# Moving the broadcast row maximum from SBUF into a PSUM score bank, with rearranged tail banks and extra waits on the tensor engine

A Trainium2 kernel in raw Bass, reviewed for correctness before it was run.

## The reference

~~~python
import numpy as np
import jax
import jax.numpy as jnp
def _softmax(x, axis=-1):
    return jax.nn.softmax(x, axis=axis)
def _gelu(x):
    return jax.nn.gelu(x, approximate=True)
def _silu(x):
    return jax.nn.silu(x)
def _sigmoid(x):
    return jax.nn.sigmoid(x)
def _layernorm(x, axis=-1, eps=1e-05):
    m = jnp.mean(x, axis=axis, keepdims=True)
    v = jnp.var(x, axis=axis, keepdims=True)
    return (x - m) / jnp.sqrt(v + eps)
def _scatter_add(tgt, idx, src, axis=0):
    return tgt.at[idx].add(src)
def _segment_sum(src, seg, n):
    return jax.ops.segment_sum(src, seg, n)
kernel_name = 'mk_xattn_seq_d1_seqx_r4_bc1146'
def setup_inputs(seed: int=0):
    np.random.seed(seed)
    _w = jnp.asarray
    def _rec_inputs():
        import jax
        import jax.numpy as jnp
        _rk = jax.random.key(seed)
        x = -0.0003929 + 0.9999 * jax.random.normal(jax.random.fold_in(_rk, 1), (32, 112, 512), jnp.float32)
        _lenS = 112 - jax.random.randint(jax.random.fold_in(_rk, 7), (32,), 0, max(1, 112 // 4) + 1, jnp.int32)
        _lenS2 = 375 - jax.random.randint(jax.random.fold_in(_rk, 8), (32,), 0, max(1, 375 // 4) + 1, jnp.int32)
        _ctx_2048P = jax.random.normal(jax.random.fold_in(_rk, 11), (32, 16, 512), jnp.float32)
        _ctx_2048c = jax.random.dirichlet(jax.random.fold_in(_rk, 511), 0.3 * jnp.ones((16,), jnp.float32), (32, 375))
        _ctx_2048t = jnp.einsum('bsk,bkd->bsd', _ctx_2048c, _ctx_2048P)
        _ctx_2048t = _ctx_2048t * jax.lax.rsqrt(jnp.mean(jnp.square(_ctx_2048t)) + 1e-12) * 0.953939
        ctx_2048 = -8.57375e-05 + 0.999917 * (_ctx_2048t + 0.3 * jax.random.normal(jax.random.fold_in(_rk, 611), (32, 375, 512), jnp.float32))
        _validS = jnp.arange(112)[None, :] < _lenS[:, None]
        _validS2 = jnp.arange(375)[None, :] < _lenS2[:, None]
        _causal = jnp.tril(jnp.ones((112, 112), dtype=bool))
        mask_BxS2_bf1 = jnp.ones((32, 375), dtype=bool)
        return (x, ctx_2048, mask_BxS2_bf1)
    x, ctx_2048, mask_BxS2_bf1 = _rec_inputs()
    def _L0_xattn_setup():
        import jax, jax.numpy as jnp
        import numpy as np
        HIDDEN = 512
        HEADS = 16
        HEAD_DIM = HIDDEN // HEADS
        LN_EPS = 1e-05
        GATE_INIT = 0.5
        def _layer_norm(x, gamma, beta):
            mu = jnp.mean(x, axis=-1, keepdims=True)
            var = jnp.mean(jnp.square(x - mu), axis=-1, keepdims=True)
            return (x - mu) * jax.lax.rsqrt(var + LN_EPS) * gamma + beta
        key = jax.random.key(seed)
        ks = jax.random.split(key, 8)
        B, T_TEXT, T_AUDIO = (4, 512, 375)
        s = 0.02
        return {'hidden_states': jax.random.normal(ks[0], (B, T_TEXT, HIDDEN), jnp.float32), 'audio_kv': jax.random.normal(ks[1], (B, T_AUDIO, HIDDEN), jnp.float32), 'audio_attention_mask': jnp.ones((B, T_AUDIO), dtype=bool), 'Wq': jax.random.normal(ks[2], (HIDDEN, HIDDEN), jnp.float32) * s, 'Wk': jax.random.normal(ks[3], (HIDDEN, HIDDEN), jnp.float32) * s, 'Wv': jax.random.normal(ks[4], (HIDDEN, HIDDEN), jnp.float32) * s, 'Wo': jax.random.normal(ks[5], (HIDDEN, HIDDEN), jnp.float32) * s, 'ln_gamma': jnp.ones((HIDDEN,), jnp.float32), 'ln_beta': jnp.zeros((HIDDEN,), jnp.float32), 'gate': jnp.array([GATE_INIT], jnp.float32)}
    _L0_xattn_all = _L0_xattn_setup()
    _L0_xattn_in = {k: v for k, v in _L0_xattn_all.items() if k in ('Wq', 'Wk', 'Wv', 'Wo', 'ln_gamma', 'ln_beta', 'gate')}
    del _L0_xattn_all
    return {'x': x, 'ctx_2048': ctx_2048, 'mask_BxS2_bf1': mask_BxS2_bf1, 'L0_xattn_Wq': _L0_xattn_in['Wq'], 'L0_xattn_Wk': _L0_xattn_in['Wk'], 'L0_xattn_Wv': _L0_xattn_in['Wv'], 'L0_xattn_Wo': _L0_xattn_in['Wo'], 'L0_xattn_ln_gamma': _L0_xattn_in['ln_gamma'], 'L0_xattn_ln_beta': _L0_xattn_in['ln_beta'], 'L0_xattn_gate': _L0_xattn_in['gate']}
def reference(x, ctx_2048, mask_BxS2_bf1, L0_xattn_Wq, L0_xattn_Wk, L0_xattn_Wv, L0_xattn_Wo, L0_xattn_ln_gamma, L0_xattn_ln_beta, L0_xattn_gate):
    import jax
    import jax.numpy as jnp
    def _L0_xattn_ref(hidden_states, audio_kv, audio_attention_mask, Wq, Wk, Wv, Wo, ln_gamma, ln_beta, gate):
        import jax, jax.numpy as jnp
        import numpy as np
        HIDDEN = 512
        HEADS = 16
        HEAD_DIM = HIDDEN // HEADS
        LN_EPS = 1e-05
        GATE_INIT = 0.5
        def _layer_norm(x, gamma, beta):
            mu = jnp.mean(x, axis=-1, keepdims=True)
            var = jnp.mean(jnp.square(x - mu), axis=-1, keepdims=True)
            return (x - mu) * jax.lax.rsqrt(var + LN_EPS) * gamma + beta
        B, Tt, D = hidden_states.shape
        Ta = audio_kv.shape[1]
        scale = HEAD_DIM ** (-0.5)
        a = _layer_norm(audio_kv, ln_gamma, ln_beta)
        Q = (hidden_states @ Wq.T).reshape(B, Tt, HEADS, HEAD_DIM).transpose(0, 2, 1, 3)
        K = (a @ Wk.T).reshape(B, Ta, HEADS, HEAD_DIM).transpose(0, 2, 1, 3)
        V = (a @ Wv.T).reshape(B, Ta, HEADS, HEAD_DIM).transpose(0, 2, 1, 3)
        scores = jnp.einsum('bhtd,bhsd->bhts', Q, K) * scale
        mask = audio_attention_mask[:, None, None, :]
        scores = jnp.where(mask, scores, jnp.float32(-jnp.inf))
        attn = jax.nn.softmax(scores, axis=-1)
        out = jnp.einsum('bhts,bhsd->bhtd', attn, V)
        out = out.transpose(0, 2, 1, 3).reshape(B, Tt, D)
        out = out @ Wo.T
        return hidden_states + jnp.tanh(gate) * out
    x = _L0_xattn_ref(x, ctx_2048, mask_BxS2_bf1, L0_xattn_Wq, L0_xattn_Wk, L0_xattn_Wv, L0_xattn_Wo, L0_xattn_ln_gamma, L0_xattn_ln_beta, L0_xattn_gate)
    return x
_drawn_inputs = setup_inputs
def setup_inputs(seed=0):
    import zlib
    import numpy as np
    out = dict(_drawn_inputs(seed))
    spreads = {'L0_xattn_ln_gamma': (1.0, 0.6), 'L0_xattn_ln_beta': (0.0, 0.8)}
    factors = {'L0_xattn_Wq': 8.0, 'L0_xattn_Wk': 8.0}
    for name, (base, spread) in spreads.items():
        noise = np.random.default_rng([zlib.crc32(name.encode()), seed]).standard_normal(out[name].shape)
        drawn = base * np.exp(spread * noise) if base else spread * noise
        out[name] = jnp.asarray(drawn.astype(out[name].dtype))
    for name, factor in factors.items():
        out[name] = (out[name] * factor).astype(out[name].dtype)
    return out
~~~

## The kernel before

This version passed the check below.

Parts that the change does not touch are left out, as marked.

~~~python
from contextlib import ExitStack
import concourse.bass as bass
from concourse import mybir
F32 = mybir.dt.float32
F32R = mybir.dt.float32r
U8 = mybir.dt.uint8
ALU = mybir.AluOpType
ACT = mybir.ActivationFunctionType
AX = mybir.AxisListType
B, T, S, D = 32, 112, 375, 512
HEADS, HD = 16, 32
KT = D // 128
HC = 128 // HD
ST, SP_ = 3, 125
SE = S + 1
GB = 4
GROUPS = B // GB
GN = GB * T
SLOTS = B * KT
PAIRS = SLOTS // 2
HT = HC * T
BLK = HT // 32
NB = 6
VB = 3
XB = 4
QB = 3
SCALE = float(HD) ** -0.5
EPS = 1e-5
LOWEST = -3e38
WARM_UP = 7
PASSES = ((0, 0), (0, 1), (1, 0))
def xattn(nc, xT, x, ctx, ctxT, mask, wqT, wkT, wvT, woT, gamma, beta, gate, out, row_max):
    es = ExitStack()
    with es:
        def sb(name, shape, dt=F32):
            return es.enter_context(nc.sbuf_tensor(name, shape, dt))
        def sem(name):
            return es.enter_context(nc.semaphore(name))
        w_kvo = [sb(f"w_{w}", [128, 2, KT, D], F32R) for w in "kvo"]
        wk, wv, wo = w_kvo
        WN = KT * D
        QN = KT * T
        STAGED = 2 * GB * QN
        shared_q = sb("shared_q", [128, STAGED + QB * QN + 4 * WN])
        staged = shared_q[:, 0:STAGED].rearrange("p (g b c t) -> p g b c t", g=2, b=GB, c=KT)
        qT = shared_q[:, STAGED:STAGED + QB * QN].rearrange("p (b c t) -> p b c t", b=QB, c=KT)
        raw0 = STAGED + QB * QN
        raw_k, raw_v, raw_o, raw_q = [
            shared_q[:, raw0 + i * WN:raw0 + (i + 1) * WN].rearrange("p (c n) -> p c n", c=KT)
            for i in (1, 2, 3, 0)]
        prob = shared_q[:, raw0:raw0 + NB * ST * HT].rearrange("p (q j n) -> p q j n", q=NB, j=ST)
        q_kept = nc.dram_tensor("q_kept", (GROUPS, 128, GB * QN), F32, kind="Internal").ap()
        XR = 4 * KT * GN
        shared_r = sb("shared_r", [128, XR], F32R)
        behind_r = nc.sbuf_base
        def cut_r(at, *shape):
# ... lines 57 to 67 left out
        x4 = [nc.alloc_sbuf_tensor_at("x4", [128, HC * ST * BLK], F32, offset=rest),
              sb("x4_odd", [128, HC * ST * BLK])]
        rmax = nc.alloc_sbuf_tensor_at("rmax", [128, 2, ST * BLK], F32,
                                       offset=rest + 4 * HC * ST * BLK)
        sizes = {"v": VB * ST * D, "pv": 8 * T, "den": 4 * T, "kT": 2 * SE, "sum": 2 * HT,
                 "free": 560}
        place, at = {}, 0
        for name, n in sizes.items():
            place[name] = at
            at += n
        shared_f = sb("shared_f", [128, at])
        f_at = nc.sbuf_base - 4 * at
        wq = nc.alloc_sbuf_tensor_at("wq", [128, 2, KT, D], F32R, offset=f_at)
        XRAW = 2 * WN
        def cut_f(name):
            return shared_f[:, place[name]:place[name] + sizes[name]]
        xraw = shared_f[:, XRAW:XRAW + 2 * KT * GN].rearrange("p (g c n) -> p g c n", g=2, c=KT)
        MASK = XRAW + 2 * KT * GN
        mask_f = shared_f[:, MASK:MASK + S]
        mask_u8 = nc.alloc_sbuf_tensor_at("mask_u8", [128, S], U8, offset=f_at + 4 * (MASK + S + 1))
        v_sb = cut_f("v").rearrange("p (b j n) -> p b j n", b=VB, j=ST)
        pv = cut_f("pv")
        den = cut_f("den")
        kT = cut_f("kT").rearrange("p (q s) -> p q s", q=2)
        psum = cut_f("sum").rearrange("p (q n) -> p q n", q=2)
        rows = sb("rows", [128, ST, D])
        cn = sb("cn", [128, 2 * KT, S])
        xy = sb("xy", [128, XB, D])
        gated = sb("gated", [128, D])
        gbo = sb("gbo", [128, D])
        mean_w = sb("mean_w", [128, 128])
        bv = sb("bv", [128, KT])
        ident = sb("ident", [128, 128])
        ones = sb("ones", [128, HD])
        maskT = sb("maskT", [128, ST, B])
        gam = sb("gam", [128, KT])
        bet = sb("bet", [128, KT])
        gat = sb("gat", [128, 1])
        stats = sb("stats", [128, ST, 6])
        mv = sb("mv", [128, 2, ST, 2])
        half = sb("half", [128, ST])
        vare = sb("vare", [128, ST])
        rs0 = sb("rs0", [128, ST])
        tmp = sb("tmp", [128, ST])
        rstd = sb("rstd", [128, 2, ST])
        top = sb("top", [128, BLK])
        dsum = sb("dsum", [128, BLK])
        rden = sb("rden", [128, BLK])
        spread = sb("spread", [128, HT])
        psum_all = es.enter_context(nc.psum_tensor("banks", [128, 8, 512], F32))
        bank = [psum_all[:, i, :] for i in range(8)]
        KB, VO = 6, 7
        last_bank = {2: (bank[2], bank[3]), 3: (bank[4], bank[5])}
        sum_k, sum_v, sum_b, part = gated, xy[:, 0, :], xy[:, 1, :], gbo
        mean_bank = {"k": bank[3], "v": bank[5]}
        bv_bank, bo_bank = bank[4][:, 0:KT], bank[5]
        ld_const = sem("ld_const")
        ld_w = {w: sem(f"ld_w{w}") for w in "kvo"}
        ld_wq = [sem(f"ld_wq{k}") for k in range(KT)]
        ld_x0 = [sem(f"ld_x0{k}") for k in range(KT)]
        ld_xT = [sem(f"ld_xT{i}") for i in range(2)]
        ld_rows = sem("ld_rows")
        ld_ctx = [sem(f"ld_ctx{i}") for i in range(2 * KT)]
        ld_x = [sem(f"ld_x{i}") for i in range(XB)]
        kept = [sem(f"kept{i}") for i in range(2)]
        ld_q = [sem(f"ld_q{i}") for i in range(QB)]
        ld_mask = sem("ld_mask")
        stored = [sem(f"stored{i}") for i in range(XB)]
        ident_done = sem("ident_done")
        ident_step = sem("ident_step")
        pad_done = sem("pad_done")
        wq_hi = sem("wq_hi")
        wq_done = sem("wq_done")
        x0_hi = sem("x0_hi")
        x0_done = sem("x0_done")
        xr_hi = sem("xr_hi")
        xr_done = sem("xr_done")
        w_hi = {w: sem(f"w_hi_{w}") for w in "kvo"}
        w_done = {w: sem(f"w_done_{w}") for w in "kvo"}
        mean_step = sem("mean_step")
        sum_ready = {w: sem(f"sum_ready_{w}") for w in "kv"}
        mean_mm = {w: sem(f"mean_mm_{w}") for w in "kv"}
        centred = {w: sem(f"centred_{w}") for w in "kv"}
        b_step = sem("b_step")
        b_ready = sem("b_ready")
        bv_mm = sem("bv_mm")
        bv_out = sem("bv_out")
        bo_ready = sem("bo_ready")
        bo_mm = sem("bo_mm")
        bo_out = sem("bo_out")
        q_mm = sem("q_mm")
        q_out = sem("q_out")
        gate_done = sem("gate_done")
        mask_f_done = sem("mask_f_done")
        mask_mm = sem("mask_mm")
# ... lines 163 to 183 left out
        spread_done = sem("spread_done")
        sub_done = sem("sub_done")
        exp_done = sem("exp_done")
        sum_half = sem("sum_half")
        sum_done = sem("sum_done")
        pv_mm = sem("pv_mm")
        pv_out = sem("pv_out")
        dsum_done = sem("dsum_done")
        rden_done = sem("rden_done")
        rspread_done = sem("rspread_done")
        o_norm = sem("o_norm")
        o_hi = sem("o_hi")
        o_done = sem("o_done")
# ... lines 197 to 209 left out
        wT = {"k": wkT, "v": wvT, "o": woT}
        def need(engine, s, value):
            if value > 0:
                engine.wait_ge(s, value)
        def q_bank(g, m):
            return bank[KT + (m + 2) % KT] if g else bank[m]
        def score_place(n, j):
            r = 3 * (n % 2) + j
# ... lines 218 to 234 left out
        def load_ctx(queue, m):
            need(queue, c_done, m - 2 * KT + 1)
            queue.dma_start(cn[:, m % (2 * KT), :], ctxT_v[m // KT, :, m % KT, :]) \
                .then_inc(ld_ctx[m % (2 * KT)], 16)
        def load_rows(queue, c):
            need(queue, stats_done, c)
            for part in (slice(0, 120), slice(120, SP_)):
                queue.dma_start(rows[part, :, :], rows_v[c, part, :, :]).then_inc(ld_rows, 16)
        @block.sync
        def _(sync):
# ... lines 245 to 250 left out
            def load_x(c):
                need(sync, stored[c % XB], c // XB * 16)
                sync.dma_start(xy[0:T, c % XB, :], x[c, :, :]).then_inc(ld_x[c % XB], 16)
            def store(c):
# ... lines 255 to 321 left out
            for m in range(PAIRS):
# ... lines 323 to 325 left out
                for n in (2 * m + 8, 2 * m + 9):
                    if n < SLOTS:
                        load_ctx(sync, n)
                if odd and c + 3 < B:
# ... lines 330 to 342 left out
        def _(pool):
# ... lines 344 to 351 left out
            def mask_bias():
                pool.wait_ge(mask_out, 1)
                pool.tensor_scalar(maskT[0:SP_, :, :], maskT[0:SP_, :, :], -1.0, 3e38,
                                   ALU.add, ALU.mult).then_inc(mask_step, 1)
                pool.wait_ge(mask_step, 1)
                pool.tensor_scalar(maskT[0:SP_, :, :], maskT[0:SP_, :, :], 3e38, None, ALU.mult) \
                    .then_inc(mask_step, 1)
                pool.wait_ge(mask_step, 2)
            STEPS = 5
# ... lines 361 to 365 left out
            def row_statistics(c):
                P = SP_
# ... lines 368 to 370 left out
                then(pool.tensor_tensor(rs0[:P, :], vare[:P, :], half[:P, :], ALU.pow))
                then(pool.tensor_tensor(tmp[:P, :], vare[:P, :], rs0[:P, :], ALU.mult))
                then(pool.tensor_tensor(tmp[:P, :], tmp[:P, :], rs0[:P, :], ALU.mult))
                then(pool.tensor_scalar(tmp[:P, :], tmp[:P, :], -0.5, 1.5, ALU.mult, ALU.add))
                if c > 1:
                    pool.wait_ge(s_out, (c - 1) * KT * ST)
                    pool.wait_ge(v_done, (c - 1) * ST)
                pool.tensor_tensor(rstd[:P, c % 2, :], tmp[:P, :], rs0[:P, :], ALU.mult) \
                    .then_inc(rstd_done, 1)
            def products(dst, raw, factor, s_step, s_ready):
                for k in range(KT):
                    to = dst if k == 0 else part
                    if k > 1:
                        pool.wait_ge(s_step, 2 * k - 1)
                    pool.tensor_scalar(to[:, :], raw[:, k, :], factor[:, k:k + 1], None, ALU.mult) \
                        .then_inc(s_step, 1)
                    if k > 0:
# ... lines 388 to 405 left out
            def sum_chunks(p):
                q, h = p % NB, p % 2
                pool.wait_ge(exp_done, p * ST + 2)
                need(pool, pv_mm, p - 1)
                pool.tensor_tensor(psum[0:SP_, h, :], prob[0:SP_, q, 0, :], prob[0:SP_, q, 1, :],
                                   ALU.add).then_inc(sum_half, 1)
# ... lines 412 to 415 left out
            def slot_pair(m):
# ... lines 417 to 429 left out
                for n in (2 * m + 6, 2 * m + 7):
                    if n < SLOTS:
                        context_lo(n)
            pool.wait_ge(ld_const, 48)
# ... lines 434 to 457 left out
            add_bias(B - 3)
            sum_chunks(SLOTS - KT)
            sum_chunks(SLOTS - KT + 1)
            result(B - 3)
            add_bias(B - 2)
# ... lines 463 to 465 left out
        def _(act):
# ... lines 467 to 535 left out
            def exponential(n):
                for j in range(ST):
                    act.wait_ge(sub_done, n * ST + j + 1)
                    act.activation(prob[0:SP_, n % NB, j, :], prob[0:SP_, n % NB, j, :],
                                   ACT.Exp, scale=SCALE).then_inc(exp_done, 1)
            def k_out(n):
                act.wait_ge(k_mm, n + 1)
                act.activation(kT[:, n % 2, :], bank[KB][:, 0:SE], ACT.Copy).then_inc(k_done, 1)
            def v_out(c, j, b=VO):
                act.wait_ge(v_mm, c * ST + j + 1)
                if j == 0:
                    act.wait_ge(rstd_done, c + 1)
                act.activation(v_sb[0:SP_, c % VB, j, :], bank[b][0:SP_, :], ACT.Copy,
                               scale=rstd[0:SP_, c % 2, j:j + 1]).then_inc(v_done, 1)
            def high_half(b):
                act.wait_ge(o_norm, b + 1)
                need(act, y_mm, b)
                act.activation(oT[:, 0, :, :].rearrange("p c t -> p (c t)"),
                               pv[:, b % 2 * HT:b % 2 * HT + HT], ACT.Copy).then_inc(o_hi, 1)
            def gated_out(b, at=VO):
                act.wait_ge(y_mm, b + 1)
                need(act, y_done, b)
                act.activation(gated[0:T, :], bank[at][0:T, :], ACT.Copy, scale=gat[0:T, 0:1]) \
                    .then_inc(y_out, 1)
            def last_high(k):
                act.wait_ge(last_norm, k + 1)
                act.activation(oT[:, 0, k, :], last_chunk(k), ACT.Copy).then_inc(last_hi, 1)
            def weighted_out(p, b=KB):
                act.wait_ge(pv_mm, p + 2)
                if p % KT == 0 and p > 0:
# ... lines 566 to 570 left out
                dst = shared_f[:, to_pv:to_pv + 2 * step] \
                    .rearrange("p (a n) -> p a n", a=2)[:, :, 0:2 * T]
                act.activation(dst, bank[b][:, 0:4 * T].rearrange("p (a n) -> p a n", a=2),
                               ACT.Copy).then_inc(pv_out, 2)
            def first_out(m):
                c, odd = divmod(m, 2)
# ... lines 577 to 582 left out
            def second_out(m):
                c, odd = divmod(m, 2)
                if not odd:
                    v_out(c, 1)
                if odd and 3 <= c < B - 1:
                    gated_out(c - 3)
            def slot_pair(m):
                c, odd = divmod(m, 2)
                if pair(m):
                    second_out(m)
                if odd and c > 1:
                    high_half(c - 2)
                if pair(m - 3):
                    weighted_out(2 * m - 6)
                if pair(m - 2):
                    exponential(2 * m - 3)
                if m == PAIRS - 1:
                    exponential(SLOTS - 4)
                if pair(m):
                    scores_out(2 * m)
                if m == PAIRS - 1:
                    exponential(SLOTS - 3)
                if pair(m):
                    scores_out(2 * m + 1)
                if pair(m + 1):
                    k_out(2 * m + 2)
                    first_out(m + 1)
                if m == -1:
                    act.wait_ge(mask_mm, 1)
                    act.activation(maskT[0:SP_, :, :],
                                   bank[3][0:SP_, 0:ST * B].rearrange("p (j b) -> p j b", j=ST),
                                   ACT.Copy).then_inc(mask_out, 1)
                for n in (2 * m + 6, 2 * m + 7):
                    if n < SLOTS:
                        context_hi(n)
                if pair(m + 1):
                    k_out(2 * m + 3)
                if pair(m - 1) and m < PAIRS - 1:
                    exponential(2 * m - 2)
            for m in range(-1, PAIRS):
                slot_pair(m)
            v_out(B - 1, 2)
            weighted_out(SLOTS - 6, 0)
            gated_out(B - 3, KB)
            high_half(B - 2)
            weighted_out(SLOTS - 4, 1)
            exponential(SLOTS - 2)
            gated_out(B - 2)
            exponential(SLOTS - 1)
            for k in range(KT):
                last_high(k)
        @block.vector
        def _(dve):
            def split(src, hi, lo, s_hi, count, s_done):
                dve.tensor_copy(hi, src).then_inc(s_hi, 1)
                dve.wait_ge(s_hi, count)
                dve.tensor_tensor(lo, src, hi.bitcast(F32), ALU.subtract).then_inc(s_done, 1)
            for k in range(KT):
                dve.wait_ge(ld_x0[k], 16)
                dve.tensor_copy(xr[:, 0, 0, k, :], xraw[:, 0, k, :]).then_inc(x0_hi, 1)
                dve.wait_ge(wq_hi, k + 1)
                dve.tensor_tensor(wq[:, 1, k, :], raw_q[:, k, :], wq[:, 0, k, :].bitcast(F32),
                                  ALU.subtract).then_inc(wq_done, 1)
                dve.wait_ge(x0_hi, k + 1)
                dve.tensor_tensor(xr[:, 0, 1, k, :], xraw[:, 0, k, :],
                                  xr[:, 0, 0, k, :].bitcast(F32), ALU.subtract) \
                    .then_inc(x0_done if k < KT - 1 else xr_done, 1)
            def x_group(n):
                i, g = divmod(n, 2)
                dve.wait_ge(ld_xT[g], (i + g) * 16)
                if n > 1:
                    dve.wait_ge(q_mm, (n - 1) * KT)
                split(xraw[:, g, :, :], xr[:, g, 0, :, :], xr[:, g, 1, :, :], xr_hi, n, xr_done)
            def statistics(c):
                dve.wait_ge(ld_rows, (c + 1) * 32)
                need(dve, rstd_done, c - 1)
                need(dve, stats_done, c)
                for j in range(ST):
                    dve.bn_stats(stats[0:SP_, j, :], rows[0:SP_, j, :]).then_inc(bn_step, 1)
                dve.wait_ge(bn_step, (c + 1) * ST)
                for j in range(ST):
                    last = dve.bn_aggr(mv[0:SP_, c % 2, j, :], stats[0:SP_, j, :])
                last.then_inc(stats_done, 1)
            def weight_lo(w, raw, dst):
                for k in range(KT):
                    dve.wait_ge(w_hi[w], k + 1)
                    dve.tensor_tensor(dst[:, 1, k, :], raw[:, k, :], dst[:, 0, k, :].bitcast(F32),
                                      ALU.subtract).then_inc(w_done[w], 1)
            def scaled_sum(w, raw, dst):
                dve.wait_ge(ld_w[w], 16)
                dve.tensor_scalar(dst[:, :], raw[:, 0, :], gam[:, 0:1], None, ALU.mult) \
                    .then_inc(sum_ready[w], 1)
                for k in range(1, KT):
                    dve.wait_ge(sum_ready[w], k)
                    dve.scalar_tensor_tensor(dst[:, :], raw[:, k, :], gam[:, k:k + 1], dst[:, :],
                                             ALU.mult, ALU.add).then_inc(sum_ready[w], 1)
            def centre(w, raw):
                dve.wait_ge(mean_mm[w], 1)
                if w == "v":
                    dve.wait_ge(b_ready, 1)
                for k in range(KT):
                    dve.scalar_tensor_tensor(raw[:, k, :], raw[:, k, :], gam[:, k:k + 1],
                                             mean_bank[w], ALU.mult, ALU.subtract) \
                        .then_inc(centred[w], 1)
            x_group(1)
            statistics(0)
            dve.wait_ge(ld_const, 48)
            scaled_sum("k", raw_k, sum_k)
            x_group(2)
            scaled_sum("v", raw_v, sum_v)
            centre("k", raw_k)
            x_group(3)
            weight_lo("k", raw_k, wk)
            centre("v", raw_v)
            x_group(4)
            weight_lo("v", raw_v, wv)
            x_group(5)
            weight_lo("o", raw_o, wo)
            statistics(1)
            x_group(6)
            x_group(7)
            dve.wait_ge(q_mm, (GROUPS - 1) * KT)
            for k in range(KT):
                dve.wait_ge(ld_ctx[k], 16)
                dve.tensor_copy(cT[:, 0, 0, k, 0:S], cn[:, k, :]).then_inc(c0_hi, 1)
                dve.wait_ge(c0_hi, k + 1)
                dve.tensor_tensor(cT[:, 0, 1, k, 0:S], cn[:, k, :],
                                  cT[:, 0, 0, k, 0:S].bitcast(F32), ALU.subtract).then_inc(c_done, 1)
            def row_maximum(p):
                dve.wait_ge(ld_max[p % 2], (p // 2 + 1) * 16)
                dve.tensor_reduce(top[:, :], x4[p % 2][:, :].rearrange("p (a k) -> p k a", k=BLK),
                                  AX.X, ALU.max).then_inc(top_done, 1)
                dve.wait_ge(top_done, p + 1)
                dve.transpose(spread[:, :].rearrange("p (k a) -> p k a", a=32),
                              top[:, :].unsqueeze(2).to_broadcast([128, BLK, 32])) \
                    .then_inc(spread_done, 1)
            def quadrant_maxima(n):
                need(dve, max_stored, 16 * (n - 1))
                for j in range(ST):
                    dve.wait_ge(s_out, n * ST + j + 1)
                    last = dve.tensor_reduce(
                        rmax[:, n % 2, BLK * j:BLK * j + BLK],
                        prob[:, n % NB, j, :].rearrange("p (k a) -> p k a", a=32),
                        AX.X, ALU.max, apply_transpose=True)
                last.then_inc(quad_max, 1)
            def subtract_maximum(p):
                dve.wait_ge(spread_done, p + 1)
                for j in range(ST):
                    dve.tensor_tensor(prob[0:SP_, p % NB, j, :], prob[0:SP_, p % NB, j, :],
                                      spread[0:SP_, :], ALU.subtract).then_inc(sub_done, 1)
            def normalise(b):
                dve.wait_ge(pv_out, b * KT + KT)
                dve.tensor_reduce(dsum[:, :], den.rearrange("p (k a) -> p k a", a=32), AX.X, ALU.max,
                                  apply_transpose=True).then_inc(dsum_done, 1)
                dve.wait_ge(dsum_done, b + 1)
                dve.reciprocal(rden[:, :], dsum[:, :]).then_inc(rden_done, 1)
                dve.wait_ge(rden_done, b + 1)
                dve.transpose(spread[:, :].rearrange("p (k a) -> p k a", a=32),
                              rden[:, :].unsqueeze(2).to_broadcast([128, BLK, 32])) \
                    .then_inc(rspread_done, 1)
                dve.wait_ge(rspread_done, b + 1)
                o = pv[:, b % 2 * HT:b % 2 * HT + HT]
                dve.tensor_tensor(o, o, spread[:, :], ALU.mult).then_inc(o_norm, 1)
            def low_half(b):
                dve.wait_ge(o_hi, b + 1)
                dve.tensor_tensor(oT[:, 1, :, :].rearrange("p c t -> p (c t)"),
                                  pv[:, b % 2 * HT:b % 2 * HT + HT],
                                  oT[:, 0, :, :].rearrange("p c t -> p (c t)").bitcast(F32),
                                  ALU.subtract).then_inc(o_done, 1)
            def last_divide(k):
                d = den[:, k * T:k * T + T]
                if k < 2:
                    dve.wait_ge(pv_out, SLOTS - 2)
                    dve.reciprocal(d, d).then_inc(last_step, 1)
                    o = last_chunk(k)
                else:
                    dve.wait_ge(pv_mm, SLOTS - KT + k + 1)
                    dve.reciprocal(d, last_bank[k][1][:, 0:T]).then_inc(last_step, 1)
                    o = last_bank[k][0][:, 0:T]
                dve.wait_ge(last_step, k + 1)
                dve.tensor_tensor(last_chunk(k), o, d, ALU.mult).then_inc(last_norm, 1)
            def last_low(k):
                dve.wait_ge(last_hi, k + 1)
                dve.tensor_tensor(oT[:, 1, k, :], last_chunk(k), oT[:, 0, k, :].bitcast(F32),
                                  ALU.subtract).then_inc(last_done, 1)
            def last_result():
                dve.wait_ge(xb_done, B)
                dve.wait_ge(y_mm, B)
                dve.wait_ge(y_done, B - 1)
                y = xy[0:T, (B - 1) % XB, :]
                dve.scalar_tensor_tensor(y, bank[KB][0:T, :], gat[0:T, 0:1], y, ALU.mult, ALU.add) \
                    .then_inc(y_done, 1)
            def without_maximum(p):
                row_maximum(p)
                subtract_maximum(p)
            def slot_pair(m):
                c, odd = divmod(m, 2)
                if odd and c > 1:
                    low_half(c - 2)
                if odd and c + 2 < B and c + 2 > 2:
                    statistics(c + 2)
                if m == 0:
                    statistics(2)
                if not odd and c > 1:
                    normalise(c - 2)
                if m == PAIRS - 1:
                    without_maximum(SLOTS - 4)
                    without_maximum(SLOTS - 3)
                quadrant_maxima(2 * m)
                quadrant_maxima(2 * m + 1)
# ... lines 793 to 798 left out
            low_half(B - 2)
            without_maximum(SLOTS - 2)
            without_maximum(SLOTS - 1)
            last_divide(0)
            last_divide(1)
# ... lines 804 to 811 left out
        def _(pe):
# ... lines 813 to 872 left out
            for _ in range(WARM_UP):
                pe.matmul(bank[7][:, 0:128], ident[:, :], ident[:, :], start=True, stop=True)
            first_q_group()
            q_group(1)
# ... lines 877 to 885 left out
            def project_k(n):
# ... lines 887 to 894 left out
                    pe.wait_ge(k_done, n)
                else:
                    need(pe, k_done, n)
                    need(pe, pv_out, n - 6)
                product(bank[KB][:, 0:SE],
                        [(wk[:, a, k, 128 * u:128 * u + 128], cT[:, c % 2, d, k, :])
                         for k in range(KT) for a, d in PASSES]).then_inc(k_mm, 1)
            def project_v(c, j, b=VO):
                if c == 0 and j == 0:
                    pe.wait_ge(q_out, GROUPS * KT)
                if j == 0 and c > 3:
                    pe.wait_ge(y_out, c - 3)
                elif b == VO:
                    need(pe, v_done, c * ST + j)
                product(bank[b][0:SP_, :],
                        [(cT[:, c % 2, d, k, SP_ * j:SP_ * j + SP_], wv[:, a, k, :])
                         for k in range(KT) for a, d in PASSES]).then_inc(v_mm, 1)
            def output(b, behind_v, at=VO):
                pe.wait_ge(o_done, b + 1)
                pe.wait_ge(v_done, behind_v)
                product(bank[at][0:T, :],
                        [(oT[:, a, k, :], wo[:, d, k, :])
                         for k in range(KT) for a, d in PASSES]).then_inc(y_mm, 1)
            def last_output():
                pe.wait_ge(y_out, B - 2)
                for k in range(KT):
                    for e, (a, d) in enumerate(PASSES):
                        if e == 0:
                            pe.wait_ge(last_hi, k + 1)
                        if a == 1:
                            pe.wait_ge(last_done, k + 1)
                        last = pe.matmul(bank[KB][0:T, :], oT[:, a, k, :], wo[:, d, k, :],
                                         start=(k == 0 and e == 0),
                                         stop=(k == KT - 1 and e == len(PASSES) - 1))
                last.then_inc(y_mm, 1)
            def scores(n):
                c, u = divmod(n, KT)
                pe.wait_ge(k_done, n + 1)
                if u == 0:
                    pe.wait_ge(ld_q[c % QB], (c // QB + 1) * 16)
                if n % 2 == 0:
                    need(pe, s_out, n * ST)
                for j in range(ST):
                    banks, places = score_place(n, j)
                    if n % 2 and j == 1:
                        pe.wait_ge(s_row, n // 2 + 1)
                    for h in range(HC):
                        part = slice(HD * h, HD * h + HD)
                        last = pe.matmul(bank[banks[h]][0:SP_, T * places[h]:T * places[h] + T],
                                         kT[part, n % 2, SP_ * j:SP_ * j + SP_],
                                         qT[part, c % QB, u, :], start=True, stop=True)
                    if n % 2 == 0 and j == 1:
                        last.then_inc(s_row, 1)
                if n % 2:
                    last.then_inc(s_mm, 1)
            def weighted(p, j, dst):
                c, u = divmod(p, KT)
                for h in range(HC):
                    col = HD * (HC * u + h)
                    pe.matmul(dst[HD * h:HD * h + HD, :], v_sb[0:SP_, c % VB, j, col:col + HD],
                              prob[0:SP_, p % NB, j, T * h:T * h + T],
                              start=(j == 0), stop=(j == ST - 1))
            def denominator(term, dst, start, stop):
                for h in range(HC):
                    last = pe.matmul(dst[HD * h:HD * h + HD, :], ones[0:SP_, :],
                                     term[0:SP_, T * h:T * h + T], start=start, stop=stop)
                return last
            def weighted_sums(p, to):
                pe.wait_ge(v_done, (p // KT + 1) * ST)
                pe.wait_ge(exp_done, (p + 2) * ST)
                for q in range(2):
                    for j in range(ST):
                        weighted(p + q, j, to[:, q * T:q * T + T])
                for q in range(2):
                    pe.wait_ge(sum_done, p + q + 1)
                    denominator(psum[:, q, :], to[:, (2 + q) * T:(3 + q) * T], True, True) \
                        .then_inc(pv_mm, 1)
            def last_weighted_sums(p):
                to, to_den = last_bank[p % KT]
                for j in range(ST):
                    pe.wait_ge(exp_done, p * ST + j + 1)
                    weighted(p, j, to[:, 0:T])
                    last = denominator(prob[:, p % NB, j, :], to_den[:, 0:T], j == 0, j == ST - 1)
                last.then_inc(pv_mm, 1)
            def transpose_mask():
                pe.wait_ge(mask_f_done, 1)
                for j in range(ST):
                    last = pe.transpose(bank[3][0:SP_, B * j:B * j + B],
                                        mask_f[0:B, SP_ * j:SP_ * j + SP_], ident[0:B, 0:B])
                last.then_inc(mask_mm, 1)
            def slot_pair(m):
                c, odd = divmod(m, 2)
                project_k(2 * m)
                if not odd:
                    project_v(c, 0)
                elif c < B - 1:
                    project_v(c, 2)
                else:
                    output(c - 3, c * ST + 2)
                if m == 0:
                    transpose_mask()
                project_k(2 * m + 1)
                if not odd:
                    project_v(c, 1)
                if odd and 3 <= c < B - 1:
                    output(c - 3, c * ST + ST)
                if pair(m - 3):
                    pe.wait_ge(k_done, 2 * m + 2)
                    weighted_sums(2 * m - 6, bank[KB])
                if m == 0:
                    pe.wait_ge(mask_out, 1)
                scores(2 * m)
                scores(2 * m + 1)
            pe.wait_ge(q_out, (GROUPS - 1) * KT + 2)
            for m in range(PAIRS):
                slot_pair(m)
            pe.wait_ge(y_out, B - 3)
            project_v(B - 1, 2)
            pe.wait_ge(s_out, SLOTS * ST)
            weighted_sums(SLOTS - 6, bank[0])
            pe.wait_ge(pv_out, SLOTS - 6)
            output(B - 3, B * ST - 1, KB)
            weighted_sums(SLOTS - 4, bank[1])
            output(B - 2, B * ST)
            last_weighted_sums(SLOTS - 2)
            last_weighted_sums(SLOTS - 1)
            last_output()
def kernel(x, ctx_2048, mask_BxS2_bf1, L0_xattn_Wq, L0_xattn_Wk, L0_xattn_Wv, L0_xattn_Wo,
           L0_xattn_ln_gamma, L0_xattn_ln_beta, L0_xattn_gate):
    import numpy as np
    import concourse.bacc as bacc
    from concourse.bass_utils import run_bass_kernel_spmd
    x = np.ascontiguousarray(x)
    arrays = {
        "in_xT": np.ascontiguousarray(x.reshape(B * T, D).T),
        "in_x": x,
        "in_ctx": np.ascontiguousarray(ctx_2048),
        "in_ctxT": np.ascontiguousarray(np.asarray(ctx_2048).transpose(0, 2, 1)),
        "in_mask": np.ascontiguousarray(mask_BxS2_bf1).view(np.uint8),
        "in_wqT": np.ascontiguousarray(np.asarray(L0_xattn_Wq).T),
        "in_wkT": np.ascontiguousarray(np.asarray(L0_xattn_Wk).T),
        "in_wvT": np.ascontiguousarray(np.asarray(L0_xattn_Wv).T),
        "in_woT": np.ascontiguousarray(np.asarray(L0_xattn_Wo).T),
        "in_gamma": np.ascontiguousarray(np.asarray(L0_xattn_ln_gamma).reshape(KT, 128).T),
        "in_beta": np.ascontiguousarray(np.asarray(L0_xattn_ln_beta).reshape(KT, 128).T),
        "in_gate": np.ascontiguousarray(L0_xattn_gate),
    }
    nc = bacc.Bacc("TRN2", target_bir_lowering=False, num_devices=1)
    args = [nc.dram_tensor(n, a.shape, mybir.dt.from_np(a.dtype), kind="ExternalInput").ap()
            for n, a in arrays.items()]
    out = nc.dram_tensor("out", (B, T, D), F32, kind="ExternalOutput").ap()
    row_stats = nc.dram_tensor("row_stats", (B, 2 * S), F32, kind="Internal").ap()
    xattn(nc, *args, out, row_stats)
    return run_bass_kernel_spmd(nc, [arrays], core_ids=[0]).results[0]["out"]
~~~

## The change

The subtraction of the row maximum reads two SBUF tensors on the vector engine. Placing its broadcast operand `spread` in PSUM bank 0 leaves one SBUF input, so the instruction no longer uses the read port shared with GpSimd. Bank 0 lies idle between the evacuation of one pair's scores and the next pair's matmuls, and a new wait on `sub_done` holds the tensor engine until the subtraction has finished. The softmax denominator gets its own SBUF buffer `rspread`, and the tail matmuls move to banks 1 to 5.

~~~diff
--- before.py
+++ after.py
@@ -112,13 +112,14 @@
         rstd = sb("rstd", [128, 2, ST])
         top = sb("top", [128, BLK])
         dsum = sb("dsum", [128, BLK])
         rden = sb("rden", [128, BLK])
-        spread = sb("spread", [128, HT])
+        rspread = sb("rspread", [128, HT])
         psum_all = es.enter_context(nc.psum_tensor("banks", [128, 8, 512], F32))
         bank = [psum_all[:, i, :] for i in range(8)]
         KB, VO = 6, 7
-        last_bank = {2: (bank[2], bank[3]), 3: (bank[4], bank[5])}
+        spread = bank[0][:, 0:HT]
+        last_bank = {2: (bank[3], bank[4]), 3: (bank[5], bank[1])}
         sum_k, sum_v, sum_b, part = gated, xy[:, 0, :], xy[:, 1, :], gbo
         mean_bank = {"k": bank[3], "v": bank[5]}
         bv_bank, bo_bank = bank[4][:, 0:KT], bank[5]
         ld_const = sem("ld_const")
@@ -621,12 +622,12 @@
                     exponential(2 * m - 2)
             for m in range(-1, PAIRS):
                 slot_pair(m)
             v_out(B - 1, 2)
-            weighted_out(SLOTS - 6, 0)
+            weighted_out(SLOTS - 6, 1)
             gated_out(B - 3, KB)
             high_half(B - 2)
-            weighted_out(SLOTS - 4, 1)
+            weighted_out(SLOTS - 4, 2)
             exponential(SLOTS - 2)
             gated_out(B - 2)
             exponential(SLOTS - 1)
             for k in range(KT):
@@ -712,9 +713,9 @@
                 dve.wait_ge(ld_max[p % 2], (p // 2 + 1) * 16)
                 dve.tensor_reduce(top[:, :], x4[p % 2][:, :].rearrange("p (a k) -> p k a", k=BLK),
                                   AX.X, ALU.max).then_inc(top_done, 1)
                 dve.wait_ge(top_done, p + 1)
-                dve.transpose(spread[:, :].rearrange("p (k a) -> p k a", a=32),
+                dve.transpose(spread.rearrange("p (k a) -> p k a", a=32),
                               top[:, :].unsqueeze(2).to_broadcast([128, BLK, 32])) \
                     .then_inc(spread_done, 1)
             def quadrant_maxima(n):
                 need(dve, max_stored, 16 * (n - 1))
@@ -736,14 +737,14 @@
                                   apply_transpose=True).then_inc(dsum_done, 1)
                 dve.wait_ge(dsum_done, b + 1)
                 dve.reciprocal(rden[:, :], dsum[:, :]).then_inc(rden_done, 1)
                 dve.wait_ge(rden_done, b + 1)
-                dve.transpose(spread[:, :].rearrange("p (k a) -> p k a", a=32),
+                dve.transpose(rspread[:, :].rearrange("p (k a) -> p k a", a=32),
                               rden[:, :].unsqueeze(2).to_broadcast([128, BLK, 32])) \
                     .then_inc(rspread_done, 1)
                 dve.wait_ge(rspread_done, b + 1)
                 o = pv[:, b % 2 * HT:b % 2 * HT + HT]
-                dve.tensor_tensor(o, o, spread[:, :], ALU.mult).then_inc(o_norm, 1)
+                dve.tensor_tensor(o, o, rspread[:, :], ALU.mult).then_inc(o_norm, 1)
             def low_half(b):
                 dve.wait_ge(o_hi, b + 1)
                 dve.tensor_tensor(oT[:, 1, :, :].rearrange("p c t -> p (c t)"),
                                   pv[:, b % 2 * HT:b % 2 * HT + HT],
@@ -933,8 +934,9 @@
                 if u == 0:
                     pe.wait_ge(ld_q[c % QB], (c // QB + 1) * 16)
                 if n % 2 == 0:
                     need(pe, s_out, n * ST)
+                    need(pe, sub_done, (n - 2) * ST)
                 for j in range(ST):
                     banks, places = score_place(n, j)
                     if n % 2 and j == 1:
                         pe.wait_ge(s_row, n // 2 + 1)
@@ -1010,14 +1012,15 @@
                 slot_pair(m)
             pe.wait_ge(y_out, B - 3)
             project_v(B - 1, 2)
             pe.wait_ge(s_out, SLOTS * ST)
-            weighted_sums(SLOTS - 6, bank[0])
+            weighted_sums(SLOTS - 6, bank[1])
             pe.wait_ge(pv_out, SLOTS - 6)
             output(B - 3, B * ST - 1, KB)
-            weighted_sums(SLOTS - 4, bank[1])
+            weighted_sums(SLOTS - 4, bank[2])
             output(B - 2, B * ST)
             last_weighted_sums(SLOTS - 2)
+            pe.wait_ge(pv_out, SLOTS - KT)
             last_weighted_sums(SLOTS - 1)
             last_output()
 def kernel(x, ctx_2048, mask_BxS2_bf1, L0_xattn_Wq, L0_xattn_Wk, L0_xattn_Wv, L0_xattn_Wo,
            L0_xattn_ln_gamma, L0_xattn_ln_beta, L0_xattn_gate):
~~~

## The check

The check is the build for the chip, then a run in the instruction-level simulator with its race detector on. The run must end, and the outputs must be finite and agree with the reference within bounds. The ways it can end:

A. it passes
B. a data race: two accesses to the same memory (SBUF, PSUM or DRAM) that nothing orders, a PSUM bank conflict among them
C. a semaphore race: a wait that different increments can meet, or an increment or clear that is not ordered with a wait and can change what the wait sees
D. deadlock or hang: instructions wait on each other for ever, whether the build finds the cycle, the simulator stops, or the run times out
E. NaN or inf turns up in an output or on the way
F. wrong values: finite, but they differ from the reference by more than the check allows
G. a read of memory that was never written or still holds another tile's data, or an access out of bounds
H. the build refuses the kernel: no space, an operand or instruction that the hardware rules do not allow, or a check of the builder such as low-precision accumulation
I. the chip stops the program with an error

## The review, before the run

**Who uses bank 0.** One pair of slots has 2 × 3 × 4 = 24 score blocks of 112 columns. A 512-column bank holds four, and banks 6 and 7 belong to `KB` and `VO`. The 24 blocks therefore fill banks 0 to 5, including bank 0 columns 0:448, which is exactly `spread = bank[0][:, 0:HT]`. Every `spread` write must fall after ACT has evacuated one pair and before PE writes the next.

**Steady state.** The DVE line that runs `without_maximum` in ordinary trips is not shown. ACT's `exponential(2 * m - 3)` and `exponential(2 * m - 2)`, and the special last trip, imply slots 2m-2 and 2m-1 after `quadrant_maxima(2 * m + 1)`.
- That call waits for `s_out` to reach (2m+2)·3, so pair m has left PSUM.
- PE's `scores(2m+2)` then waits for `sub_done` at 2m·3, which covers slots 0 to 2m-1.
- Both sides are ordered, and the new wait adds no cycle, because those subtractions need only scores up to pair m.

**Last pair: the place deserving the least trust.** At `m == PAIRS - 1`, DVE takes a different order. It runs `without_maximum(SLOTS - 4)` and `without_maximum(SLOTS - 3)` before `quadrant_maxima(2 * m)`. With SLOTS = 128, these are slots 124 and 125, and PE is about to write scores 126 and 127.
- PE at n = 126 waits for `s_out` ≥ 378 and `sub_done` ≥ (126-2)·3 = 372. The latter covers slots 0 to 123, so nothing waits for 124 or 125 (378 would be needed).
- DVE's waits before these writes are `o_hi`, `ld_max`, `top_done` and, between the two slots, `spread_done`. `o_hi` leads back only to `output(B-4)`, which PE issues before these scores. `ld_max` depends on the maxima of slots 124 and 125. None follows `scores(126)` or its evacuation.
- PE's other waits do not close the gap. `weighted_sums(120)` needs `exp_done` up to slot 121. `k_done` for 126 and 127 comes from ACT's previous trip.
- ACT runs `exponential(SLOTS - 4)` before `scores_out(SLOTS - 2)`, so slot 124's subtraction must finish before ACT evacuates slot 126. Likewise slot 125's subtraction precedes the evacuation of slot 127.

The DVE transpose into bank 0, and the three subtractions that read it, are thus unordered against PE matmuls into the same columns and partitions. Either side can overwrite the other. The Trainium skill's PSUM page also calls concurrent access by two engines to one bank and quadrant a collision. The old SBUF `spread` made this early order safe.

**Tail banks.** `weighted_sums(SLOTS - 6, bank[1])` and `weighted_out(SLOTS - 6, 1)` agree, as do the bank 2 calls. `last_bank[3]` reuses bank 1 only after `pe.wait_ge(pv_out, SLOTS - KT)`, which is 124 and is met by the evacuation of slots 122 and 123. Banks 3, 4 and 5 are free after `s_out` reaches `SLOTS * ST`. The last two `without_maximum` calls use bank 0 after that count too, and PE no longer writes bank 0 there.

**`rspread`.** It has the old buffer's size and place. Only `normalise` uses it, with `rspread_done` between write and read. Safe.

**Operands.** The PSUM write is fp32, and the subtraction has one PSUM input and one SBUF input. No GpSimd or DMA instruction touches `spread`. A refusal of the transpose output is unlikely.

**Early use of bank 0.** Q projection drains long before the first `spread` write in trip 1, which follows `s_out` for pair 1.

**Semaphore counts.** `sub_done` rises by three per slot from DVE only, in slot order. No wait exceeds its total of 384.

**Numerics.** The arithmetic is unchanged. If the race went unreported, some of the scores of slots 126 and 127 or the maxima for 124 and 125 could be corrupted, giving wrong values.

Chances: A 6%, B 84%, C 1%, D 2%, E 1%, F 3%, G 1%, H 2%, I 0%.

Forecast: B.

## The result

The version failed with a data race.

~~~text
PsumBankConflict: PSUM bank conflict (core 0): DVE WRITE(banks) and the earlier PE WRITE(banks) both use PSUM bank 0, partitions 0-31, and nothing orders them: the earlier instruction is PE instruction #6902 and engine DVE is only synchronized with PE instructions through #6857. Two engines may not access one 2048-byte PSUM bank within the same 32-partition quadrant at the same time, reads included and whether or not their bytes overlap (here partitions 0-124 on PE and 0-127 on DVE): the bank is one single-ported RAM per partition and the hardware does not arbitrate. On trn2 the NEFF runs to completion and NRT reports TRAINIUM_NC_ERROR_TYPE_PSUM_COLLISION (NRT_EXEC_COMPLETED_WITH_ERR, code 1004), a colliding read can return corrupted data and a colliding Activation or DVE write is mostly dropped; measured for every pairing of a PE write, an Activation read or write and a DVE read or write in one block, clean across quadrants and across banks. Order the two with a semaphore wait, or put them on different banks. (neuron-cc's scheduler fences such pairs, in a pass concourse does not run; Tile serializes the accesses to each PSUM bank.)
Prior Instruction I-16401 :  PE Matmult wait:S[k_done]>=128 out=[dt.float32@banks_set+336:[[4096, 125], [1, 112]]] in=[dt.float32@shared_q_set+4368:[[13120, 32], [1, 112]], dt.float32@shared_f_set+6328:[[8160, 32], [1, 125]]] start_tensor_calc=True stop_tensor_calc=True tile_size=(32, 128) tile_position=(0, 0) 
Current Instruction I-8295 : DVE StreamTranspose wait:S[top_done]>=125 out=[dt.float32@banks_set:[[4096, 128], [1, 448]]] in=[dt.float32@top_set:[[14, 128], [1, 14], [0, 32]]]  update:S[spread_done]++1
~~~

## The repair

A later version passed the same check. Against the failing version:

~~~diff
--- before.py
+++ after.py
@@ -703,40 +703,42 @@
             x_group(6)
             x_group(7)
             dve.wait_ge(q_mm, (GROUPS - 1) * KT)
             for k in range(KT):
                 dve.wait_ge(ld_ctx[k], 16)
                 dve.tensor_copy(cT[:, 0, 0, k, 0:S], cn[:, k, :]).then_inc(c0_hi, 1)
                 dve.wait_ge(c0_hi, k + 1)
                 dve.tensor_tensor(cT[:, 0, 1, k, 0:S], cn[:, k, :],
                                   cT[:, 0, 0, k, 0:S].bitcast(F32), ALU.subtract).then_inc(c_done, 1)
+            def maxima_of(p):
+                return rspread[:, :] if p // 2 == PAIRS - 2 else spread
             def row_maximum(p):
                 dve.wait_ge(ld_max[p % 2], (p // 2 + 1) * 16)
                 dve.tensor_reduce(top[:, :], x4[p % 2][:, :].rearrange("p (a k) -> p k a", k=BLK),
                                   AX.X, ALU.max).then_inc(top_done, 1)
                 dve.wait_ge(top_done, p + 1)
-                dve.transpose(spread.rearrange("p (k a) -> p k a", a=32),
+                dve.transpose(maxima_of(p).rearrange("p (k a) -> p k a", a=32),
                               top[:, :].unsqueeze(2).to_broadcast([128, BLK, 32])) \
                     .then_inc(spread_done, 1)
             def quadrant_maxima(n):
                 need(dve, max_stored, 16 * (n - 1))
                 for j in range(ST):
                     dve.wait_ge(s_out, n * ST + j + 1)
                     last = dve.tensor_reduce(
                         rmax[:, n % 2, BLK * j:BLK * j + BLK],
                         prob[:, n % NB, j, :].rearrange("p (k a) -> p k a", a=32),
                         AX.X, ALU.max, apply_transpose=True)
                 last.then_inc(quad_max, 1)
             def subtract_maximum(p):
                 dve.wait_ge(spread_done, p + 1)
                 for j in range(ST):
                     dve.tensor_tensor(prob[0:SP_, p % NB, j, :], prob[0:SP_, p % NB, j, :],
-                                      spread[0:SP_, :], ALU.subtract).then_inc(sub_done, 1)
+                                      maxima_of(p)[0:SP_, :], ALU.subtract).then_inc(sub_done, 1)
             def normalise(b):
                 dve.wait_ge(pv_out, b * KT + KT)
                 dve.tensor_reduce(dsum[:, :], den.rearrange("p (k a) -> p k a", a=32), AX.X, ALU.max,
                                   apply_transpose=True).then_inc(dsum_done, 1)
                 dve.wait_ge(dsum_done, b + 1)
                 dve.reciprocal(rden[:, :], dsum[:, :]).then_inc(rden_done, 1)
                 dve.wait_ge(rden_done, b + 1)
                 dve.transpose(rspread[:, :].rearrange("p (k a) -> p k a", a=32),
                               rden[:, :].unsqueeze(2).to_broadcast([128, BLK, 32])) \
~~~

## Which parts matter

Each of these was run through the same check:

- only the part of the repair at lines 712 to 712 (from `def row_maximum(p):`) of the failing version: failed with a data race, as before
- the repair without its part at lines 717 to 717 (from `dve.transpose(spread.rearrange("p (k a) -> p k a", a=32),`) of the failing version: failed with a data race, as before
- the repair without its part at lines 733 to 733 (from `spread[0:SP_, :], ALU.subtract).then_inc(sub_done, 1)`) of the failing version: failed with a data race ("PsumBankConflict: PSUM bank conflict (core 0): DVE READ(banks) and the earlier PE WRITE(banks) both use PSUM bank 0, partitions 0-31, and nothing orders them: the earlier instruction is PE instruction #6902 and engine DVE is only synchronized with PE instructions through #6857. Two engines may not access one 2048-byte PSUM bank within the same 32-partition quadrant at the same time, reads included and whether or not their bytes overlap (here partitions 0-124 on PE and 0-124 on DVE): the bank is one single-ported RAM per partition and the hardware does no")

## Why

The change sets `spread = bank[0][:, 0:HT]`, so the vector engine writes a bank that also holds score blocks. The guard it adds for the tensor engine is `need(pe, sub_done, (n - 2) * ST)` in `scores`, taken at even `n`. That guard suits the ordinary trips but not the last one.

In the last trip, `m = 63`, with `SLOTS` = 128. DVE code order there is `without_maximum(SLOTS - 4)`, `without_maximum(SLOTS - 3)`, then `quadrant_maxima(2 * m)`. So slots 124 and 125 are transposed into bank 0 and subtracted before DVE waits for any evacuation of pair 63.

PE reaches `scores(126)` in the same trip. It waits for `s_out` ≥ 378, meaning pair 62 has left PSUM. It also waits for `sub_done` ≥ (126 - 2)·3 = 372, which covers slots 0 to 123. Holding PE until slots 124 and 125 are subtracted would need 378. Before those bank 0 accesses DVE has no wait behind these scores either, so the two engines are unordered both ways.

The message fits this exactly:

- The DVE instruction waits for `S[top_done]>=125`. Since `row_maximum(p)` waits for `p + 1`, `p` is 124. Its output is 448 columns from the start of `banks`.
- The PE instruction waits for `S[k_done]>=128`. Since `scores(n)` waits for `n + 1`, `n` is 127. Its output is `banks_set+336`, which is bank 0, columns 336 to 447.
- The operands agree. `shared_q_set+4368` is 3584 + 448 + 336, which is `qT` slot 31 % 3 = 1 with `u` = 3. `shared_f_set+6328` is the `kT` start, 5952, plus 376, the odd half with `j` = 0. It is therefore the first matmul of slot 127.

In this run the matmul came first and the transpose second.

The repair adds `maxima_of(p)`, which returns `rspread[:, :]` when `p // 2 == PAIRS - 2`, that is for slots 124 and 125 only. The transpose writes `maxima_of(p)` and the subtraction reads `maxima_of(p)[0:SP_, :]`.

The part runs show that both uses are needed. The definition alone failed as before. Without the transpose part it also failed as before. Without the subtraction part the checker reported `DVE READ(banks)` against the same PE instruction #6902.

This cures the fault and does not merely silence the check. DVE no longer touches bank 0 while PE may be writing pair 63. Slots 126 and 127 go back to bank 0 only after `quadrant_maxima(127)` has waited for `s_out` 384, and the tail matmuls use other banks. `rspread` belongs to DVE alone, and the repaired version passed. The price is that the subtractions of two slots have two SBUF inputs again.

The moved tail banks and `pe.wait_ge(pv_out, SLOTS - KT)` have nothing to do with the fault. They stayed unchanged in the version that passed.

Raising the guard at `n` = 126 to 378 should also order the pair, at the cost of holding PE until DVE has finished slot 125. Not run. The evidence does not show what output values the failing version would have given.

## On a chip

It can do harm on a chip, depending on timing: the Trainium skill's PSUM page says two engines in one bank and quadrant at once raise `PSUM_COLLISION`, with corrupted reads and mostly dropped vector writes. Even without exact overlap in time, the code lets the transpose overwrite scores not yet evacuated, or lets the matmul overwrite maxima not yet subtracted. No chip run is shown.

## The review in hindsight

The forecast was right, in letter and in place. The deciding step was reading the last trip's DVE order against the new wait: the wait of 372 "covers slots 0 to 123, so nothing waits for 124 or 125 (378 would be needed)". The tool then named slot 124's transpose and a matmul of slot 127.

One side statement was inexact: "`o_hi` leads back only to `output(B-4)`". ACT runs `k_out(127)` in trip 62, before `high_half(29)` in trip 63, so `o_hi` also follows `project_k(127)`, which PE issues after that output. This fits the message: from #6857 to #6902 is 45, and 32 matmuls of `weighted_sums`, 12 of `scores(126)` and one of `scores(127)` make 45, if each matmul counts as one instruction. The reach still ends before the scores, so the conclusion stood.

## What to carry to other kernels

When a scratch operand moves from SBUF into a PSUM bank that another engine also writes, the bank needs an ordering in both directions for every trip, including the special first and last ones. A wait derived from the steady-state order must be worked out again wherever a trip reorders the work. Here, with the scratch left in bank 0, the last trip needed a count of 378 and got 372. If the scratch is moved for only some trips, its write and its read must both move: the runs with only one of them moved still failed.
